# A change to a kernel

A Trainium2 kernel in Tile for eight cores. Each change is traced through the code before it is run; then its result is given, and at the end why.

## The inputs

From the reference program:

~~~python
kernel_name = 'mk_conv_attn_hybrid_d2_conv_nhwc96_b0d37e'
~~~

The reference program's inputs, by name, type and shape, before any split over the cores:

~~~text
x: bfloat16 [4, 64, 64, 96]
L0_conv_ln_gamma: bfloat16 [96]
L0_conv_ln_beta: bfloat16 [96]
L0_conv_W_in: bfloat16 [96, 4896]
L0_conv_b_in: bfloat16 [4896]
L0_conv_W_out: bfloat16 [96, 96]
L0_conv_b_out: bfloat16 [96]
L1_attn_Wqkv: bfloat16 [96, 288]
L1_attn_bqkv: bfloat16 [288]
L1_attn_Wff: bfloat16 [96, 96]
L1_attn_bff: bfloat16 [96]
L1_ffn_W1: bfloat16 [384, 96]
L1_ffn_b1: bfloat16 [384]
L1_ffn_W2: bfloat16 [96, 384]
L1_ffn_b2: bfloat16 [96]
~~~

## The kernel

This version passes the check below. Lines that stand in the diff are not repeated here, as marked.

~~~python
import numpy as np
import ml_dtypes
import concourse.bass as bass
from concourse import mybir
from concourse.libnrt import get_dma_mask_from_physical, logical_to_physical_core_id
from concourse.libnrt import PhysicalAddress
BF = mybir.dt.bfloat16
F32 = mybir.dt.float32
F16 = mybir.dt.float16
U16 = mybir.dt.uint16
# ... lines 11 to 16 stand in the diff
CH = 512
NCH = T // CH
NG = 4
GRP = 512
MAGIC = float(3 * 2 ** 30)
def input_shard_spec():
    return {"x": (("core_a", "core_b"), None, None, None)}
def _tables():
    bf = np.zeros((128, 128 + 144 + 96 + 96 + 64 + 96 + 64 * 12), np.float32)
    off = {}
    pos = 0
    def put(name, arr):
        nonlocal pos
        off[name] = (pos, arr.shape[0], arr.shape[1])
        bf[: arr.shape[0], pos:pos + arr.shape[1]] = arr
        pos += arr.shape[1]
    put("ident", np.eye(128, dtype=np.float32))
    ind = np.zeros((128, 144), np.float32)
    for cg in range(3):
        for p in range(128):
            ind[p, cg * 48 + cg * 16 + p // 8] = 1.0
    put("ind", ind)
    j = -1.0 / 96.0
    jhi = float(np.float32(j).astype(ml_dtypes.bfloat16))
    put("jhi", np.full((96, 96), jhi, np.float32))
    put("jlo", np.full((96, 96), j - jhi, np.float32))
    oh = np.zeros((96, 64), np.float32)
    for k in range(8):
        oh[:, k * 8 + k] = 1.0
    put("oh", oh)
    hm = np.zeros((96, 96), np.float32)
    for h in range(6):
        hm[h * 16:(h + 1) * 16, h * 16:(h + 1) * 16] = 0.25
    put("hm", hm)
    sel = np.zeros((8, 8 * 96), np.float32)
    for k in range(8):
        sel[k, k * 96:(k + 1) * 96] = 1.0
    put("sel", sel)
    f = np.zeros((96, 288), np.float32)
    f[:, 0:96] = np.eye(96) - 1.0 / 96.0
    for c in range(96):
        g = c // 3
        f[g * 3:(g + 1) * 3, 96 + c] = 1.0 / 3.0
    f[:, 192:288] = np.eye(96)
    return bf.astype(ml_dtypes.bfloat16), off, f
def kernel(tc, ins, outs):
    nc = tc.nc
    out = outs[0]
    x = ins["x"]
# ... lines 66 to 71 stand in the diff
        tc.sbuf_pool(name="work", bufs=2) as wp,
    ):
        yo = cp.tile([H, NG * GRP], BF, name="yo")
        s1o = cp.tile([C, C], BF, name="s1o")
        gath = cp.tile([128, 8, NG, 384], BF, name="gath")
        with tc.collective(
# ... lines 78 to 100 stand in the diff
        o, r, n = off[name]
        return tabs[0:r, o:o + n]
    ident = K("ident")
    i96 = ident[0:C, 0:C]
    hb_sp = nc.sync.partition_id() % 2
    hb_pe = nc.tensor.partition_id() % 2
    NW = 3 * H + 3 * 768
    W = cp.tile([C + 1, NW], BF, name="W")
    b_in2 = b_in.rearrange("(o n) -> o n", o=1)
    big_in = W_in[:, 3 * C:].rearrange("c (k n) -> c k n", k=3)
    big_b = b_in2[:, 3 * C:].rearrange("c (k n) -> c k n", k=3)
    for base, dst in ((2 * C, 0), (0, H)):
        nc.sync.dma_start(out=W[0:C, dst:dst + H], in_=W_in[:, bass.ds(hb_sp * H + base, H)])
        nc.sync.dma_start(out=W[C:C + 1, dst:dst + H], in_=b_in2[:, bass.ds(hb_sp * H + base, H)])
    Wv = W[:, 3 * H:].rearrange("c (k n) -> c k n", k=3)
    nc.sync.dma_start(out=Wv[0:C], in_=big_in[:, :, bass.ds(hb_sp * 768, 768)])
    nc.sync.dma_start(out=Wv[C:C + 1], in_=big_b[:, :, bass.ds(hb_sp * 768, 768)])
# ... lines 118 to 132 stand in the diff
    nc.gpsimd.dma_start(out=Wqkv[C:C + 1, :], in_=ins["L1_attn_bqkv"].rearrange("(o n) -> o n", o=1))
    Wff = cp.tile([C, C], BF, name="Wff")
# ... lines 135 to 161 stand in the diff
    ysb = cp.tile([H, 2, NG * GRP], BF, name="ysb")
    tsb = cp.tile([C, NG * GRP], BF, name="tsb")
    M = cp.tile([C + 1, C], BF, name="M")
    W1T = cp.tile([C, 3, 128], F16, name="W1T")
    W2T = cp.tile([128, 3, C], F16, name="W2T")
    b1f = cp.tile([128, 3], F32, name="b1f")
    b2h = cp.tile([128, C], F16, name="b2h")
    WqT = cp.tile([C, C + 1], BF, name="WqT")
    s1 = cp.tile([C, C], BF, name="s1")
    n1 = cp.tile([C, C], BF, name="n1")
    e97 = cp.tile([1, C + 1], BF, name="e97")
    nc.vector.memset(e97[:], 0.0)
    nc.vector.memset(e97[:, C:C + 1], 1.0)
# ... lines 175 to 198 stand in the diff
    ):
        scan_phase(**{k: v for k, v in locals().items()})
    with tc.psum_pool(name="pst", bufs=1) as pst:
        tail_phase(**{k: v for k, v in locals().items() if k not in ("psb", "psm")})
# ... lines 203 to 308 stand in the diff
        for cg in range(3):
            nc.sync.dma_start(out=dbc[:, cg, :],
# ... lines 311 to 349 stand in the diff
        for arm in tc.SwitchCoreId([ET.Pool], n=128):
            r = arm.logical % 8
# ... lines 352 to 461 stand in the diff
~~~

## The check

Each version is built for the chip and then run in the instruction-level simulator with its race detector on. The run must end, and the outputs must be finite and agree with the reference within bounds. A version can fail by a data race, a semaphore race, a deadlock, NaN or inf, wrong values, a read of memory that it has not written, or a refusal by the build. The simulator fills memory that was never written with NaN and refuses most reads of bytes that still belong to an earlier tile. Tile gives a tile its slot at its first write; tiles of one tag take their slots in the order in which the code first writes them, while other ready work may be reordered; a deadlock over slots is found when the kernel is built. The race detector takes semaphore waits and drains, with what follows from them, as order. Queue order serves between TensorE's matmuls and transposes, except in the row-tile case below; on another engine it does not order a compute instruction's write after an earlier compute instruction's read, whatever the distance. It also counts as data races, when nothing orders them, two engines on one PSUM bank and 32-partition quadrant, reads included; two matmuls from different row tiles of one tiling mode into one bank and quadrant; and two Pool instructions in which different Q7 cores both read or both write the same 16 partitions, the cores being counted from each operand's start partition. A wait on an engine's compute instruction covers its earlier compute instructions. Most reads of SBUF or PSUM bytes last written under another tensor's name are refused, padding included.

## Change 1, to the kernel above

~~~diff
--- before.py
+++ after.py
@@ -11,6 +11,8 @@
 AL = mybir.AluOpType
 AF = mybir.ActivationFunctionType
 ET = mybir.EngineType
+LNEXP = "natural_log_exp_and_others"
+NU = 24
 C = 96
 H = 48
 T = 4096
@@ -66,6 +68,8 @@
     tab, off, ftab = _tables()
     tab_d = nc.inline_tensor(tab, name="tab_bf")
     ftab_d = nc.inline_tensor(ftab, name="tab_f32")
+    one_d = (nc.inline_tensor(np.ones((1, T), ml_dtypes.bfloat16), name="one_bf"),
+             nc.inline_tensor(np.ones((1, T), np.float16), name="one_hf"))
     W_in, b_in = ins["L0_conv_W_in"], ins["L0_conv_b_in"]
     with (
         tc.sbuf_pool(name="const", bufs=1) as cp,
@@ -78,23 +82,24 @@
             replica_groups=[list(range(8))],
             shared_outs=[yo[:], s1o[:], gath[:]],
             sems=6 + NG,
-        ) as cc:
-            body(nc, tc, cc, ins, out, x, tab, off, tab_d, ftab_d, W_in, b_in,
+        ) as cc, tc.manual_schedule():
+            body(nc, tc, cc, ins, out, x, tab, off, tab_d, ftab_d, one_d, W_in, b_in,
                  cp, wp, yo, s1o, gath)
 def peer(arm, rank):
     logical = arm.logical - arm.logical % 8 + rank
     phys = logical_to_physical_core_id(logical, arm.node_id_4)
     pa = PhysicalAddress.from_phys(phys, node_id=arm.node_id_4)
     return pa, get_dma_mask_from_physical(arm.pa.phys, phys)
-def body(nc, tc, cc, ins, out, x, tab, off, tab_d, ftab_d, W_in, b_in,
+def body(nc, tc, cc, ins, out, x, tab, off, tab_d, ftab_d, one_d, W_in, b_in,
          cp, wp, yo, s1o, gath):
-    nc.scalar.preload_act_table_set("natural_log_exp_and_others")
+    nc.scalar.preload_act_table_set(LNEXP)
+    tabs = cp.tile([128, tab.shape[1]], BF, name="tabs")
+    nc.sync.dma_start(out=tabs[:, 0:128], in_=tab_d[:, 0:128])
     xt = cp.tile([128, 8, 4, C], BF, name="xt")
     xv = x.rearrange("b h w c -> (b h w) c").rearrange("(m p j) c -> p m j c", p=128, j=4)
-    for i, eng in enumerate((nc.sync, nc.scalar, nc.sync, nc.scalar)):
+    for i, eng in enumerate((nc.scalar, nc.sync, nc.scalar, nc.sync)):
         eng.dma_start(out=xt[:, 2 * i:2 * i + 2], in_=xv[:, 2 * i:2 * i + 2])
-    tabs = cp.tile([128, tab.shape[1]], BF, name="tabs")
-    nc.gpsimd.dma_start(out=tabs[:], in_=tab_d[:, :])
+    nc.scalar.dma_start(out=tabs[:, 128:], in_=tab_d[:, 128:])
     ftabs = cp.tile([C, 288], F32, name="ftabs")
     nc.gpsimd.dma_start(out=ftabs[:], in_=ftab_d[:, :])
     def K(name):
@@ -118,15 +123,25 @@
     nc.sync.dma_start(out=W[0:C, 2 * H:3 * H], in_=W_in[:, bass.ds(hb_sp * H + C, H)])
     nc.sync.dma_start(out=W[C:C + 1, 2 * H:3 * H], in_=b_in2[:, bass.ds(hb_sp * H + C, H)])
     AO, BO, CO = 3 * H, 3 * H + 768, 3 * H + 1536
+    xT = cp.tile([C + 1, T], BF, name="xT")
+    xn = cp.tile([C + 1, T], F16, name="xn")
+    ua = cp.tile([C + 1, NG * GRP], BF, name="ua")
+    nc.gpsimd.dma_start(out=xT[C:C + 1, :], in_=one_d[0][:, :])
+    nc.gpsimd.dma_start(out=xn[C:C + 1, :], in_=one_d[1][:, :])
     gam8 = cp.tile([8, C], BF, name="gam8")
-    nc.scalar.dma_start(out=gam8[:], in_=ins["L0_conv_ln_gamma"].rearrange("(o n) -> o n", o=1).to_broadcast([8, C]))
+    nc.gpsimd.dma_start(out=gam8[:], in_=ins["L0_conv_ln_gamma"].rearrange("(o n) -> o n", o=1).to_broadcast([8, C]))
     betab = cp.tile([C, 1], BF, name="betab")
-    nc.scalar.dma_start(out=betab[:], in_=ins["L0_conv_ln_beta"].rearrange("(n o) -> n o", o=1))
-    Wo = cp.tile([H, 2, C], BF, name="Wo")
-    nc.sync.dma_start(out=Wo[:, 0, :], in_=ins["L0_conv_W_out"][bass.ds(hb_sp * H, H), :])
-    nc.sync.dma_start(out=Wo[:, 1, :], in_=ins["L0_conv_W_out"][bass.ds(H - hb_sp * H, H), :])
+    nc.gpsimd.dma_start(out=betab[:], in_=ins["L0_conv_ln_beta"].rearrange("(n o) -> n o", o=1))
+    w1 = cp.tile([128, 3, C], BF, name="w1")
+    nc.gpsimd.dma_start(out=w1[:], in_=ins["L1_ffn_W1"].rearrange("(b p) c -> p b c", p=128))
+    w2 = cp.tile([C, 384], BF, name="w2")
+    nc.gpsimd.dma_start(out=w2[:], in_=ins["L1_ffn_W2"][:, :])
+    b1 = cp.tile([128, 3, 1], BF, name="b1")
+    nc.gpsimd.dma_start(out=b1[:], in_=ins["L1_ffn_b1"].rearrange("(b p o) -> p b o", p=128, o=1))
+    b2 = cp.tile([128, C], BF, name="b2")
+    nc.gpsimd.dma_start(out=b2[:], in_=ins["L1_ffn_b2"].rearrange("(o n) -> o n", o=1).to_broadcast([128, C]))
     Ib = cp.tile([C + 1, C], BF, name="Ib")
-    nc.vector.tensor_copy(Ib[0:C, :], i96)
+    nc.gpsimd.dma_start(out=Ib[0:C, :], in_=tab_d[0:C, 0:C])
     nc.gpsimd.dma_start(out=Ib[C:C + 1, :], in_=ins["L0_conv_b_out"].rearrange("(o n) -> o n", o=1))
     Wqkv = cp.tile([C + 1, 288], BF, name="Wqkv")
     nc.gpsimd.dma_start(out=Wqkv[0:C, :], in_=ins["L1_attn_Wqkv"][:, :])
@@ -135,27 +150,17 @@
     nc.gpsimd.dma_start(out=Wff[:], in_=ins["L1_attn_Wff"][:, :])
     bff = cp.tile([1, C], BF, name="bff")
     nc.gpsimd.dma_start(out=bff[:], in_=ins["L1_attn_bff"].rearrange("(o n) -> o n", o=1))
-    w1 = cp.tile([128, 3, C], BF, name="w1")
-    nc.gpsimd.dma_start(out=w1[:], in_=ins["L1_ffn_W1"].rearrange("(b p) c -> p b c", p=128))
-    w2 = cp.tile([C, 384], BF, name="w2")
-    nc.gpsimd.dma_start(out=w2[:], in_=ins["L1_ffn_W2"][:, :])
-    b1 = cp.tile([128, 3, 1], BF, name="b1")
-    nc.gpsimd.dma_start(out=b1[:], in_=ins["L1_ffn_b1"].rearrange("(b p o) -> p b o", p=128, o=1))
-    b2 = cp.tile([128, C], BF, name="b2")
-    nc.gpsimd.dma_start(out=b2[:], in_=ins["L1_ffn_b2"].rearrange("(o n) -> o n", o=1).to_broadcast([128, C]))
+    nc.gpsimd.dma_start(out=ua[C:C + 1, :], in_=one_d[0][:, 0:NG * GRP])
+    Wo = cp.tile([H, 2, C], BF, name="Wo")
+    nc.sync.dma_start(out=Wo[:, 0, :], in_=ins["L0_conv_W_out"][bass.ds(hb_sp * H, H), :])
+    nc.sync.dma_start(out=Wo[:, 1, :], in_=ins["L0_conv_W_out"][bass.ds(H - hb_sp * H, H), :])
     eps = cp.tile([128, 2], F32, name="eps")
     nc.vector.memset(eps[:, 0:1], 1e-5)
     nc.vector.memset(eps[:, 1:2], 1e-3)
-    ones = cp.tile([128, 128], BF, name="ones")
+    ones = cp.tile([128, 512], BF, name="ones")
     nc.vector.memset(ones[:], 1.0)
     onef = cp.tile([1, C], F32, name="onef")
     nc.vector.memset(onef[:], 1.0)
-    xT = cp.tile([C + 1, T], BF, name="xT")
-    xn = cp.tile([C + 1, T], F16, name="xn")
-    ua = cp.tile([C + 1, NG * GRP], BF, name="ua")
-    nc.gpsimd.memset(xT[C:C + 1, :], 1.0)
-    nc.gpsimd.memset(xn[C:C + 1, :], 1.0)
-    nc.gpsimd.memset(ua[C:C + 1, :], 1.0)
     du = cp.tile([C, T + 1], F16, name="du")
     nc.vector.memset(du[:, 0:1], 0.0)
     gd = cp.tile([H, T], F16, name="gd")
@@ -175,24 +180,31 @@
     def q_mul(ap16):
         u = ap16.bitcast(U16)
         nc.vector.tensor_scalar(u, u, MAGIC, MAGIC, AL.add, AL.subtract)
-    def norm(src, dst, n, alloc, evac):
-        zc = alloc([C, n], "zc")
-        nc.tensor.matmul(zc[:], i96, src, start=True, stop=False)
-        nc.tensor.matmul(zc[:], K("jhi"), src, start=False, stop=False)
-        nc.tensor.matmul(zc[:], K("jlo"), src, start=False, stop=True)
-        sq = wp.tile([C, n], BF, name="sq2")
-        nc.scalar.activation(sq[:], zc[:], AF.Square)
-        zs = wp.tile([C, n], BF, name="zs")
-        evac(zs[:], zc[:])
-        vs = alloc([1, n], "vv")
-        nc.tensor.matmul(vs[:], ones[0:C, 0:1], sq[:], start=True, stop=True)
-        lv = wp.tile([1, n], F32, name="lv2")
-        nc.scalar.activation(lv[:], vs[:], AF.Ln, bias=eps[0:1, 0:1], scale=1.0 / 96.0)
-        rf = wp.tile([1, n], F32, name="rf2")
-        nc.scalar.activation(rf[:], lv[:], AF.Exp, scale=-0.5)
-        rb = alloc([C, n], "rb")
-        nc.tensor.matmul(rb[:], onef[:], rf[:], start=True, stop=True)
-        nc.vector.tensor_tensor(dst, zs[:], rb[:], AL.mult)
+    def norm(src, dst, n, alloc, between):
+        hold = {}
+        def one():
+            zc = alloc([C, n], "zc")
+            nc.tensor.matmul(zc[:], i96, src, start=True, stop=False)
+            nc.tensor.matmul(zc[:], K("jhi"), src, start=False, stop=False)
+            nc.tensor.matmul(zc[:], K("jlo"), src, start=False, stop=True)
+            hold["sq"] = sq = wp.tile([C, n], BF, name="sq2")
+            nc.scalar.activation(sq[:], zc[:], AF.Square)
+            hold["zs"] = zs = wp.tile([C, n], BF, name="zs")
+            nc.vector.tensor_copy(zs[:], zc[:])
+        def two():
+            vs = alloc([1, n], "vv")
+            nc.tensor.matmul(vs[:], ones[0:C, 0:1], hold["sq"][:], start=True, stop=True)
+            lv = wp.tile([1, n], F32, name="lv2", bufs=1)
+            nc.scalar.activation(lv[:], vs[:], AF.Ln, bias=eps[0:1, 0:1], scale=1.0 / 96.0)
+            hold["rf"] = rf = wp.tile([1, n], F16, name="rf2")
+            nc.scalar.activation(rf[:], lv[:], AF.Exp, scale=-0.5)
+        def three():
+            rb = alloc([C, n], "rb")
+            nc.tensor.matmul(rb[:], oneh[0:1, 0:C], hold["rf"][:], start=True, stop=True)
+            nc.vector.tensor_tensor(dst, hold["zs"][:], rb[:], AL.mult)
+        return one, two, three
+    oneh = cp.tile([1, C], F16, name="oneh")
+    nc.vector.memset(oneh[:], 1.0)
     with (
         tc.psum_pool(name="psb", bufs=2) as psb,
         tc.psum_pool(name="psm", bufs=1) as psm,
@@ -203,106 +215,105 @@
 def scan_phase(nc, tc, cc, ins, cp, wp, psb, psm, yo, s1o, xt, K, ident, i96, hb_pe, W, AO, BO, CO,
                gam8, betab, Wo, Ib, Wqkv, Wff, bff, w1, w2, b1, b2, eps, ones, xT, xn, ua, du, gd, ysb, tsb,
                M, W1T, W2T, b1f, b2h, WqT, s1, n1, e97, q_mul, norm, ftabs, **_):
-    def big(name):
-        return psb.tile([128, 2, CH], F32, name=name, tag="big")
-    def misc(shape, dt, name):
+    def big(shape, dt, name):
+        return psb.tile(shape, dt, name=name, tag="big")
+    def misc(shape, name, dt=F32):
         return psm.tile(shape, dt, name=name, tag="misc", bufs=2)
-    def ytile(shape, name):
-        return psm.tile(shape, F32, name=name, tag="y", bufs=1)
+    def warm(n):
+        p = misc([128, CH], "warm")
+        for _ in range(n):
+            nc.tensor.matmul(p[:], ones[:, 0:128], ones[:], start=True, stop=True)
+    warm(7)
     bst = cp.tile([C, 8, 6], F32, name="bst")
     for m in range(8):
-        tp = psb.tile([C, 4, 128], BF, name="tp", tag="big") if m % 2 else misc([C, 4, 128], BF, "tp")
+        tp = big([C, 4, 128], BF, "tp") if m % 2 else misc([C, 4, 128], "tp", BF)
         for j in range(4):
             nc.tensor.transpose(tp[:, j, :], xt[:, m, j, :], ident)
         nc.vector.bn_stats(bst[:, m, :], tp[:].rearrange("c j p -> c (j p)"))
         nc.scalar.copy(xT[0:C, m * CH:(m + 1) * CH].rearrange("c (p j) -> c j p", j=4), tp[:])
+    warm(8)
     st = cp.tile([C, 8], F32, name="st")
     nc.vector.bn_aggr(st[:, 0:2], bst[:].rearrange("c a b -> c (a b)"))
     nc.vector.scalar_tensor_tensor(st[:, 1:2], st[:, 0:1], st[:, 0:1], st[:, 1:2], AL.mult, AL.add)
-    gs = misc([C, 2], F32, "gs")
+    gs = misc([C, 2], "gs")
     nc.tensor.matmul(gs[:], ftabs[:, 96:192], st[:, 0:2], start=True, stop=True)
     nc.vector.tensor_copy(st[:, 2:4], gs[:])
     nc.vector.scalar_tensor_tensor(st[:, 4:5], st[:, 2:3], st[:, 2:3], st[:, 3:4], AL.mult, AL.subtract)
     nc.scalar.activation(st[:, 5:6], st[:, 4:5], AF.Ln, bias=eps[0:C, 0:1], scale=-1.0)
     nc.scalar.activation(st[:, 6:7], st[:, 5:6], AF.Exp, scale=-0.5)
     W1 = cp.tile([C + 1, C], F16, name="Wcen")
+    nc.vector.scalar_tensor_tensor(st[:, 7:8], st[:, 2:3], -1.0, st[:, 6:7], AL.mult, AL.mult)
     nc.vector.tensor_scalar(W1[0:C, :], ftabs[:, 0:96], st[:, 6:7], None, AL.mult)
-    nc.vector.scalar_tensor_tensor(st[:, 7:8], st[:, 2:3], -1.0, st[:, 6:7], AL.mult, AL.mult)
-    po = misc([1, C], F32, "po")
+    po = misc([1, C], "po")
     nc.tensor.matmul(po[:], st[:, 7:8], ftabs[:, 0:96], start=True, stop=True)
     nc.vector.tensor_copy(W1[C:C + 1, :], po[:])
     selg = cp.tile([8, 8, C], F16, name="selg")
-    nc.vector.tensor_tensor(selg[:], K("sel").rearrange("p (a b) -> p a b", a=8),
+    nc.gpsimd.tensor_tensor(selg[:], K("sel").rearrange("p (a b) -> p a b", a=8),
                             gam8[:, None, :].to_broadcast([8, 8, C]), AL.mult)
     betaf = cp.tile([C, 1], F32, name="betaf")
-    nc.vector.tensor_copy(betaf[:], betab[:])
-    z = cp.tile([C, T], F16, name="z")
+    nc.gpsimd.tensor_copy(betaf[:], betab[:])
     oh = K("oh").rearrange("p (a b) -> p a b", a=8)
-    last_exp = [None]
-    def layer_norm(lo, hi):
-        vs = psm.tile([8, CH], F32, name="vs", tag="kv", bufs=1)
-        for m in range(lo, hi):
-            zp = misc([C, CH], F32, "zp")
-            nc.tensor.matmul(zp[:], W1[:], xT[:, m * CH:(m + 1) * CH], start=True, stop=True)
-            nc.vector.tensor_copy(z[:, m * CH:(m + 1) * CH], zp[:])
-            sq = wp.tile([C, CH], BF, name="sq")
-            nc.scalar.activation(sq[:], zp[:], AF.Square)
-            nc.tensor.matmul(vs[:], oh[:, m, :], sq[:], start=(m == lo), stop=(m == hi - 1))
-        lv = wp.tile([8, CH], F32, name="lv", bufs=1)
-        nc.scalar.activation(lv[:], vs[:], AF.Ln, bias=eps[0:8, 1:2], scale=1.0 / 96.0)
-        rf = wp.tile([8, CH], F16, name="rf", bufs=1)
-        last_exp[0] = nc.scalar.activation(rf[:], lv[:], AF.Exp, scale=-0.5)
-        for m in range(lo, hi):
-            rb = misc([C, CH], F32, "rb")
-            nc.tensor.matmul(rb[:], selg[:, m, :], rf[:], start=True, stop=True)
-            sl = slice(m * CH, (m + 1) * CH)
-            nc.vector.tensor_tensor(xn[0:C, sl], z[:, sl], rb[:], AL.mult)
-            nc.vector.tensor_scalar(xn[0:C, sl], xn[0:C, sl], betaf[:], None, AL.add)
-            dup = misc([C, CH], F32, "dup")
-            nc.tensor.matmul(dup[:], W[:, 0:C], xn[:, sl], start=True, stop=True)
-            nc.scalar.copy(du[:, m * CH + 1:(m + 1) * CH + 1], dup[:])
-    def gates():
-        for m in range(8):
-            sl = slice(m * CH, (m + 1) * CH)
-            gp = misc([H, CH], F32, "gp")
-            nc.tensor.matmul(gp[:], W[:, C:C + H], xn[:, sl], start=True, stop=True)
-            gsb = wp.tile([H, CH], F16, name="gsb")
-            sg = nc.scalar.activation(gsb[:], gp[:], AF.Sigmoid)
-            tc.add_manual_dep(sg.ins, last_exp[0].ins.name,
-                              mybir.DependencyInfo(mybir.DependencyClass.NoSync, mybir.DependencyReason.DATA),
-                              reason="one activation table switch")
-            nc.vector.tensor_tensor(gd[:, sl], gsb[:], du[0:H, m * CH + 1:(m + 1) * CH + 1], AL.mult)
-    def post_weights():
-        w1h = cp.tile([128, 3, C], F16, name="w1h")
-        nc.vector.tensor_copy(w1h[:], w1[:])
-        q_mul(w1h[:])
-        w1b = cp.tile([128, 3, C], BF, name="w1b")
-        nc.vector.tensor_copy(w1b[:], w1h[:])
-        w2h = cp.tile([C, 384], F16, name="w2h")
-        nc.vector.tensor_copy(w2h[:], w2[:])
-        q_mul(w2h[:])
-        w2b = cp.tile([C, 384], BF, name="w2b")
-        nc.vector.tensor_copy(w2b[:], w2h[:])
-        for b in range(3):
-            tp = misc([C, 128], BF, "tw1")
-            nc.tensor.transpose(tp[:], w1b[:, b, :], ident)
-            nc.vector.tensor_copy(W1T[:, b, :], tp[:])
-            tp2 = misc([128, C], BF, "tw2")
-            nc.tensor.transpose(tp2[:], w2b[:, b * 128:(b + 1) * 128], i96)
-            nc.vector.tensor_copy(W2T[:, b, :], tp2[:])
-        b1h = cp.tile([128, 3], F16, name="b1h")
-        nc.vector.tensor_copy(b1h[:], b1[:, :, 0])
-        q_mul(b1h[:])
-        nc.vector.tensor_copy(b1f[:], b1h[:])
-        nc.vector.tensor_copy(b2h[:], b2[:])
-        q_mul(b2h[:])
-        tq = misc([C, C + 1], BF, "tq")
+    vs = psm.tile([8, CH], F32, name="vs", tag="kv", bufs=1)
+    for i in range(4):
+        zp = big([C, 2, CH], F32, "zp")
+        for j in range(2):
+            m = 2 * i + j
+            nc.tensor.matmul(zp[:, j, :], W1[:], xT[:, m * CH:(m + 1) * CH], start=True, stop=True)
+        sq = wp.tile([C, 2, CH], BF, name="sq")
+        nc.scalar.activation(sq[:], zp[:], AF.Square)
+        nc.vector.tensor_copy(xn[0:C, 2 * i * CH:2 * (i + 1) * CH].rearrange("c (a b) -> c a b", a=2), zp[:])
+        for j in range(2):
+            m = 2 * i + j
+            nc.tensor.matmul(vs[:], oh[:, m, :], sq[:, j, :], start=(m == 0), stop=(m == 7))
+    warm(6)
+    lv = wp.tile([8, CH], F32, name="lv", bufs=1)
+    nc.scalar.activation(lv[:], vs[:], AF.Ln, bias=eps[0:8, 1:2], scale=1.0 / 96.0)
+    rf = wp.tile([8, CH], F16, name="rf", bufs=1)
+    nc.scalar.activation(rf[:], lv[:], AF.Exp, scale=-0.5)
+    w1h = cp.tile([128, 3, C], F16, name="w1h")
+    w1b = cp.tile([128, 3, C], BF, name="w1b")
+    w2h = cp.tile([C, 384], F16, name="w2h")
+    w2b = cp.tile([C, 384], BF, name="w2b")
+    b1h = cp.tile([128, 3], F16, name="b1h")
+    for h_, o_ in ((w1h[:], w1[:]), (w2h[:], w2[:]), (b1h[:], b1[:, :, 0]), (b2h[:], b2[:])):
+        nc.vector.tensor_copy(h_, o_)
+    for h_ in (w1h, w2h, b1h, b2h):
+        q_mul(h_[:])
+    nc.vector.tensor_copy(w1b[:], w1h[:])
+    nc.vector.tensor_copy(w2b[:], w2h[:])
+    nc.vector.tensor_copy(b1f[:], b1h[:])
+    def weights(b):
+        tp = misc([C, 128], "tw1", BF)
+        nc.tensor.transpose(tp[:], w1b[:, b, :], ident)
+        nc.scalar.copy(W1T[:, b, :], tp[:])
+        tp2 = misc([128, C], "tw2", BF)
+        nc.tensor.transpose(tp2[:], w2b[:, b * 128:(b + 1) * 128], i96)
+        nc.scalar.copy(W2T[:, b, :], tp2[:])
+    def wq():
+        tq = misc([C, C + 1], "tq", BF)
         nc.tensor.transpose(tq[:], Wqkv[:, 0:C], ident[0:C + 1, 0:C + 1])
-        nc.vector.tensor_copy(WqT[:], tq[:])
-    ind = K("ind").rearrange("p (a b) -> p a b", a=3)
-    prev = [None, None, None]
-    xTv = xT[:].rearrange("c (k h w) -> c k h w", h=2, w=256)
-    def chunk(m):
+        nc.scalar.copy(WqT[:], tq[:])
+    def scale(m):
+        sl = slice(m * CH, (m + 1) * CH)
+        rb = misc([C, CH], "rb")
+        nc.tensor.matmul(rb[:], selg[:, m, :], rf[:], start=True, stop=True)
+        nc.vector.tensor_tensor(xn[0:C, sl], xn[0:C, sl], rb[:], AL.mult)
+        eng = nc.vector if m == 0 else nc.gpsimd
+        eng.tensor_scalar(xn[0:C, sl], xn[0:C, sl], 1.0, betaf[:], AL.mult, AL.add)
+    def delta(m):
+        sl = slice(m * CH, (m + 1) * CH)
+        dup = misc([C, CH], "dup")
+        nc.tensor.matmul(dup[:], W[:, 0:C], xn[:, sl], start=True, stop=True)
+        nc.scalar.copy(du[:, m * CH + 1:(m + 1) * CH + 1], dup[:])
+    def gate(m):
+        sl = slice(m * CH, (m + 1) * CH)
+        gp = misc([H, CH], "gp")
+        nc.tensor.matmul(gp[:], W[:, C:C + H], xn[:, sl], start=True, stop=True)
+        gsb = wp.tile([H, CH], F16, name="gsb")
+        nc.scalar.activation(gsb[:], gp[:], AF.Sigmoid)
+        nc.vector.tensor_tensor(gd[:, sl], gsb[:], du[0:H, m * CH + 1:(m + 1) * CH + 1], AL.mult)
+    rows = {}
+    def spread(m):
         c0 = m * CH
         dbc = wp.tile([128, 3, CH], F16, name="dbc")
         ubc = wp.tile([128, 3, CH], F16, name="ubc")
@@ -311,39 +322,48 @@
                               in_=du[cg * 16:(cg + 1) * 16, c0:c0 + CH].rearrange("(a o) t -> a o t", o=1).to_broadcast([16, 8, CH]))
             nc.sync.dma_start(out=ubc[:, cg, :],
                               in_=du[H + cg * 16:H + (cg + 1) * 16, c0 + 1:c0 + 1 + CH].rearrange("(a o) t -> a o t", o=1).to_broadcast([16, 8, CH]))
-        yp = ytile([H, CH], "yp")
-        for cg in range(3):
-            def proj(base, name):
-                p = big(name)
-                for sh in range(2):
-                    o = base + cg * 256 + sh
-                    nc.tensor.matmul(p[:, sh, :], W[:, o:o + 255:2], xn[:, c0:c0 + CH], start=True, stop=True)
-                sb = wp.tile([128, 2, CH], F16, name=name + "s")
-                nc.scalar.copy(sb[:], p[:])
-                return sb
-            a_s = proj(AO, "pa")
-            b_s = proj(BO, "pb")
-            ap_ = wp.tile([128, 2, CH], F16, name="ap_")
-            nc.vector.tensor_tensor(ap_[:], a_s[:], dbc[:, cg:cg + 1, :].to_broadcast([128, 2, CH]), AL.mult)
-            bp_ = wp.tile([128, 2, CH], F16, name="bp_")
-            nc.gpsimd.tensor_tensor(bp_[:], b_s[:], ubc[:, cg:cg + 1, :].to_broadcast([128, 2, CH]), AL.mult)
-            c_s = proj(CO, "pc")
-            g = wp.tile([128, 2, CH], BF, name="g%d" % cg)
+        rows[m] = dbc, ubc
+    ind = K("ind").rearrange("p (a b) -> p a b", a=3)
+    xTv = xT[:].rearrange("c (k h w) -> c k h w", h=2, w=256)
+    a_s, b_s, c_s, ap_, bp_, g_, cg_, yp_ = ({} for _ in range(8))
+    def proj(k):
+        m, cg = divmod(k, 3)
+        c0 = m * CH
+        for base, name, dst, bufs in ((AO, "pa", a_s, 3), (BO, "pb", b_s, 3), (CO, "pc", c_s, 4)):
+            p = big([128, 2, CH], F32, name)
             for sh in range(2):
-                init = 0.0 if m == 0 else prev[cg][:, sh, CH - 1:CH]
-                nc.vector.tensor_tensor_scan(g[:, sh, :], ap_[:, sh, :], bp_[:, sh, :], init, AL.mult, AL.add)
-            prev[cg] = g
-            cgp = wp.tile([128, 2, CH], BF, name="cgp")
-            eng = nc.gpsimd if (m * 3 + cg) % 2 == 0 else nc.vector
-            eng.tensor_tensor(cgp[:], c_s[:], g[:], AL.mult)
-            for sh in range(2):
-                nc.tensor.matmul(yp[:], ind[:, cg, :], cgp[:, sh, :],
-                                 start=(cg == 0 and sh == 0), stop=(cg == 2 and sh == 1))
-        return yp
-    def finish(m, yp):
+                o = base + cg * 256 + sh
+                nc.tensor.matmul(p[:, sh, :], W[:, o:o + 255:2], xn[:, c0:c0 + CH], start=True, stop=True)
+            dst[k] = wp.tile([128, 2, CH], F16, name=name + "s", bufs=bufs)
+            nc.scalar.copy(dst[k][:], p[:])
+    def mul_a(k):
+        m, cg = divmod(k, 3)
+        ap_[k] = wp.tile([128, 2, CH], F16, name="ap_")
+        nc.vector.tensor_tensor(ap_[k][:], a_s.pop(k)[:], rows[m][0][:, cg:cg + 1, :].to_broadcast([128, 2, CH]), AL.mult)
+    def mul_b(k):
+        m, cg = divmod(k, 3)
+        bp_[k] = wp.tile([128, 2, CH], F16, name="bp_", bufs=3)
+        nc.gpsimd.tensor_tensor(bp_[k][:], b_s.pop(k)[:], rows[m][1][:, cg:cg + 1, :].to_broadcast([128, 2, CH]), AL.mult)
+    def scan(k, sh):
+        if sh == 0:
+            g_[k] = wp.tile([128, 2, CH], BF, name="g%d" % (k % 3))
+        init = 0.0 if k < 3 else g_[k - 3][:, sh, CH - 1:CH]
+        nc.vector.tensor_tensor_scan(g_[k][:, sh, :], ap_[k][:, sh, :], bp_[k][:, sh, :], init, AL.mult, AL.add)
+    def mul_c(k):
+        cg_[k] = wp.tile([128, 2, CH], BF, name="cgp", bufs=3)
+        eng = nc.vector if k % 3 == 0 else nc.gpsimd
+        eng.tensor_tensor(cg_[k][:], c_s.pop(k)[:], g_[k][:], AL.mult)
+    def total(k):
+        m, cg = divmod(k, 3)
+        if cg == 0:
+            yp_[m] = psm.tile([H, CH], F32, name="yp", tag="y", bufs=1)
+        for sh in range(2):
+            nc.tensor.matmul(yp_[m][:], ind[:, cg, :], cg_[k][:, sh, :],
+                             start=(cg == 0 and sh == 0), stop=(cg == 2 and sh == 1))
+    def finish(m):
         c0 = m * CH
         nc.vector.tensor_tensor(ysb[:, :, m * 256:(m + 1) * 256],
-                                yp[:].rearrange("c (h w) -> c h w", h=2),
+                                yp_[m][:].rearrange("c (h w) -> c h w", h=2),
                                 gd[:, c0:c0 + CH].rearrange("c (h w) -> c h w", h=2), AL.mult)
     def send(idx, k0, k1):
         cs = slice(k0 * 256, k1 * 256)
@@ -352,110 +372,165 @@
             pa, mask = peer(arm, r ^ 1)
             cc.remote_dma(yo[:, cs], ysb[:, 1 - r % 2, cs], remote_sem=cc.sems[idx],
                           pid=pa.pnc, routing_id=pa.rid, dma_engine_mask=mask)
+    def arrive(idx, k0, k1):
+        cs = slice(k0 * 256, k1 * 256)
         cc.wait_inc(cc.sems[idx], 16, acquire=[yo[:, cs]])
+    kvp = [None]
     def post(k0, k1):
         n = (k1 - k0) * 256
         cs = slice(k0 * 256, k1 * 256)
-        tp = misc([C, n], F32, "tps")
-        nc.tensor.matmul(tp[:], Ib[:], xTv[:, k0:k1, bass.ds(hb_pe, 1), :], start=True, stop=False)
-        nc.tensor.matmul(tp[:], Wo[:, 0, :], ysb[:, bass.ds(hb_pe, 1), cs], start=False, stop=False)
-        nc.tensor.matmul(tp[:], Wo[:, 1, :], yo[:, cs], start=False, stop=True)
-        nc.scalar.copy(tsb[:, cs], tp[:])
-        norm(tsb[:, cs], ua[0:C, cs], n, lambda sh, nm: misc(sh, F32, nm), nc.vector.tensor_copy)
-        kvt = big("kvt")
         nt = n // 128
-        for s in range(nt):
-            nc.tensor.matmul(kvt[:, s // 2, (s % 2) * 192:(s % 2) * 192 + 192],
-                             ua[:, k0 * 256 + s * 128:k0 * 256 + (s + 1) * 128], Wqkv[:, C:3 * C], start=True, stop=True)
-        kvs = wp.tile([128, 2, 384], BF, name="kvs")
-        nc.scalar.copy(kvs[:, 0:nt // 2, :], kvt[:, 0:nt // 2, 0:384])
-        for s in range(nt):
-            kk = kvs[:, s // 2, (s % 2) * 192:(s % 2) * 192 + 96]
-            vv = kvs[:, s // 2, (s % 2) * 192 + 96:(s % 2) * 192 + 192]
-            nc.tensor.matmul(kvp[:], vv, kk, start=(k0 == 0 and s == 0), stop=(k1 == 8 and s == nt - 1))
-    layer_norm(0, 2)
-    yp0 = chunk(0)
-    layer_norm(2, 8)
-    gates()
-    finish(0, yp0)
-    post_weights()
-    kvp = psm.tile([C, C], F32, name="kvp", tag="kv", bufs=1)
-    finish(1, chunk(1))
-    finish(2, chunk(2))
-    send(0, 0, 2)
-    finish(3, chunk(3))
-    post(0, 2)
-    finish(4, chunk(4))
-    send(1, 2, 4)
-    finish(5, chunk(5))
-    post(2, 4)
-    finish(6, chunk(6))
-    send(2, 4, 6)
-    finish(7, chunk(7))
-    send(3, 6, 8)
-    post(4, 6)
-    post(6, 8)
-    nc.vector.tensor_tensor(s1[:], kvp[:], K("hm"), AL.mult)
+        hold = {}
+        def first():
+            tp = misc([C, n], "tps")
+            nc.tensor.matmul(tp[:], Ib[:], xTv[:, k0:k1, bass.ds(hb_pe, 1), :], start=True, stop=False)
+            nc.tensor.matmul(tp[:], Wo[:, 0, :], ysb[:, bass.ds(hb_pe, 1), cs], start=False, stop=False)
+            nc.tensor.matmul(tp[:], Wo[:, 1, :], yo[:, cs], start=False, stop=True)
+            nc.scalar.copy(tsb[:, cs], tp[:])
+        def kv():
+            kvs = hold["kvs"] = wp.tile([128, 4, 192], BF, name="kvs")
+            for q in range(nt // 2):
+                kvt = misc([128, 384], "kvt")
+                for s in range(2):
+                    o = k0 * 256 + (2 * q + s) * 128
+                    nc.tensor.matmul(kvt[:, s * 192:(s + 1) * 192], ua[:, o:o + 128], Wqkv[:, C:3 * C],
+                                     start=True, stop=True)
+                nc.scalar.copy(kvs[:, 2 * q:2 * q + 2, :], kvt[:].rearrange("p (s e) -> p s e", s=2))
+        def outer():
+            if kvp[0] is None:
+                kvp[0] = psm.tile([C, C], F32, name="kvp", tag="kv", bufs=1)
+            kvs = hold["kvs"]
+            for s in range(nt):
+                nc.tensor.matmul(kvp[0][:], kvs[:, s, 96:192], kvs[:, s, 0:96],
+                                 start=(k0 == 0 and s == 0), stop=(k1 == 8 and s == nt - 1))
+        return [first, *norm(tsb[:, cs], ua[0:C, cs], n, misc, None), kv, outer]
+    jobs = {}
+    def at(slot, fn, *args):
+        jobs.setdefault(slot, []).append((fn, args))
+    for m in range(2, 8):
+        at(m - 2, scale, m)
+    for m in range(2, 8):
+        at(m - 1, delta, m)
+        at(3 * m - 3, spread, m)
+    for m in range(8):
+        at(m, gate, m)
+    for b in range(3):
+        at(8 + b, weights, b)
+    at(11, wq)
+    at(7, nc.scalar.preload_act_table_set, LNEXP)
+    plan = [(0, 0, 2, 8), (1, 2, 4, 14), (2, 4, 6, 20), (3, 6, 7, 23), (4, 7, 8, 25)]
+    for idx, k0, k1, s0 in plan:
+        at(s0, send, idx, k0, k1)
+        at(s0 + 1, arrive, idx, k0, k1)
+        for i, fn in enumerate(post(k0, k1)):
+            at(s0 + 2 + i, fn)
+    scale(0)
+    delta(0)
+    spread(0)
+    scale(1)
+    delta(1)
+    proj(0)
+    proj(1)
+    spread(1)
+    mul_b(0)
+    mul_a(0)
+    last = max(jobs)
+    for k in range(last + 1):
+        if 0 <= k - 2 < NU:
+            total(k - 2)
+        if k + 2 < NU:
+            proj(k + 2)
+        if k < NU:
+            scan(k, 0)
+        if k + 1 < NU:
+            mul_b(k + 1)
+            mul_a(k + 1)
+        if k < NU:
+            scan(k, 1)
+        if 0 <= k - 1 < NU:
+            mul_c(k - 1)
+        if 0 <= k - 2 < NU and (k - 2) % 3 == 2:
+            finish((k - 2) // 3)
+        for fn, args in jobs.get(k, ()):
+            fn(*args)
+    nc.vector.tensor_tensor(s1[:], kvp[0][:], K("hm"), AL.mult)
     for arm in tc.SwitchCoreId([ET.Pool], n=128):
         pa, mask = peer(arm, (arm.logical % 8) ^ 1)
         cc.remote_dma(s1o[:], s1[:], remote_sem=cc.sems[5], pid=pa.pnc, routing_id=pa.rid, dma_engine_mask=mask)
     cc.wait_inc(cc.sems[5], 16, acquire=[s1o[:]])
-    n1p = misc([C, C], F32, "n1p")
+    n1p = misc([C, C], "n1p")
     nc.tensor.matmul(n1p[:], s1[:], Wff[:], start=True, stop=False)
     nc.tensor.matmul(n1p[:], s1o[:], Wff[:], start=False, stop=True)
     nc.vector.tensor_copy(n1[:], n1p[:])
-    mp = misc([C + 1, C], F32, "mp")
+    mp = misc([C + 1, C], "mp")
     nc.tensor.matmul(mp[:], WqT[:], n1[:], start=True, stop=False)
     nc.tensor.matmul(mp[:], e97[:], bff[:], start=False, stop=True)
     nc.vector.tensor_copy(M[:], mp[:])
 def tail_phase(nc, tc, cc, out, cp, wp, pst, gath, i96, tsb, ua, M, W1T, W2T, b1f, b2h, q_mul, norm, **_):
-    for grp in range(NG):
+    ov = out.rearrange("b h w c -> b (h w c)").rearrange("b (k h q e) -> b k h q e", k=8, h=2, q=64)
+    def alloc(shape, name):
+        return pst.tile(shape, F32, name=name)
+    def group(grp):
         gs_ = slice(grp * GRP, (grp + 1) * GRP)
-        t2p = pst.tile([C, GRP], F32, name="t2p")
-        nc.tensor.matmul(t2p[:], i96, tsb[:, gs_], start=True, stop=False)
-        nc.tensor.matmul(t2p[:], M[:], ua[:, gs_], start=False, stop=True)
-        t2 = wp.tile([C, GRP], BF, name="t2")
-        nc.scalar.copy(t2[:], t2p[:])
+        t2 = wp.tile([C, GRP], BF, name="t2", bufs=3)
         xq = wp.tile([C, GRP], F16, name="xq")
-        norm(t2[:], xq[:], GRP, lambda sh, nm: pst.tile(sh, F32, name=nm), nc.vector.tensor_copy)
-        q_mul(xq[:])
-        h1 = wp.tile([128, 3, GRP], F16, name="h1", bufs=1)
-        h2 = wp.tile([128, 3, GRP], F16, name="h2")
-        for b in range(3):
-            hp = pst.tile([128, GRP], F32, name="hp", bufs=2)
-            nc.tensor.matmul(hp[:], W1T[:, b, :], xq[:], start=True, stop=True)
-            nc.scalar.copy(h1[:, b, :], hp[:])
-            nc.vector.tensor_scalar(h2[:, b, :], h1[:, b, :], b1f[:, b:b + 1], 0.0, AL.add, AL.max)
-        q_mul(h2[:])
-        yq = pst.tile([128, 4, C], F32, name="yq")
-        for j in range(4):
+        hold = {}
+        def start():
+            t2p = alloc([C, GRP], "t2p")
+            nc.tensor.matmul(t2p[:], i96, tsb[:, gs_], start=True, stop=False)
+            nc.tensor.matmul(t2p[:], M[:], ua[:, gs_], start=False, stop=True)
+            nc.scalar.copy(t2[:], t2p[:])
+        one, two, three = norm(t2[:], xq[:], GRP, alloc, None)
+        def quant():
+            three()
+            q_mul(xq[:])
+        def hidden():
+            h1 = wp.tile([128, 3, GRP], F16, name="h1", bufs=1)
+            h2 = hold["h2"] = wp.tile([128, 3, GRP], F16, name="h2")
             for b in range(3):
-                nc.tensor.matmul(yq[:, j, :], h2[:, b, j:GRP:4], W2T[:, b, :], start=(b == 0), stop=(b == 2))
-        y1 = wp.tile([128, 4, C], F16, name="y1")
-        nc.scalar.copy(y1[:], yq[:])
-        y2 = wp.tile([128, 4, C], F16, name="y2")
-        nc.vector.tensor_tensor(y2[:], y1[:], b2h[:, None, :].to_broadcast([128, 4, C]), AL.add)
-        rs = pst.tile([128, 4, C], F32, name="rs")
-        for j in range(4):
-            nc.tensor.matmul(rs[:, j, :], t2[:, j:GRP:4], i96, start=True, stop=True)
-        fin = wp.tile([128, 384], BF, name="fin", bufs=4)
-        nc.vector.tensor_tensor(fin[:].rearrange("p (a b) -> p a b", a=4), rs[:], y2[:], AL.add)
-        sem = cc.sems[6 + grp]
-        ov = out.rearrange("b h w c -> b (h w c)").rearrange("b (k h q e) -> b k h q e", k=8, h=2, q=64)
-        for arm in tc.SwitchCoreId([ET.Pool], n=128):
-            r = arm.logical % 8
-            if r == 0:
-                cnt = 0
-                for s in range(1, 8):
-                    ps = logical_to_physical_core_id(arm.logical + s, arm.node_id_4)
-                    cnt += bin(get_dma_mask_from_physical(ps, arm.pa.phys)).count("1")
-                cc.wait_inc(sem, cnt, acquire=[gath[:]])
-                for s in range(8):
-                    src = fin[:] if s == 0 else gath[:, s, grp, :]
-                    for kk in range(2):
-                        nc.gpsimd.dma_start(out=ov[s // 2, 2 * grp + kk, s % 2],
-                                            in_=src[kk * 64:(kk + 1) * 64, :])
-            else:
-                pa, mask = peer(arm, 0)
-                cc.remote_dma(gath[:, r, grp, :], fin[:], remote_sem=sem,
-                              pid=pa.pnc, routing_id=pa.rid, dma_engine_mask=mask)
+                hp = pst.tile([128, GRP], F32, name="hp", bufs=2)
+                nc.tensor.matmul(hp[:], W1T[:, b, :], xq[:], start=True, stop=True)
+                nc.scalar.copy(h1[:, b, :], hp[:])
+                nc.vector.tensor_scalar(h2[:, b, :], h1[:, b, :], b1f[:, b:b + 1], 0.0, AL.add, AL.max)
+            q_mul(h2[:])
+        def final():
+            h2 = hold["h2"]
+            yq = alloc([128, 4, C], "yq")
+            for j in range(4):
+                for b in range(3):
+                    nc.tensor.matmul(yq[:, j, :], h2[:, b, j:GRP:4], W2T[:, b, :], start=(b == 0), stop=(b == 2))
+            y1 = wp.tile([128, 4, C], F16, name="y1")
+            nc.scalar.copy(y1[:], yq[:])
+            rs = alloc([128, 4, C], "rs")
+            for j in range(4):
+                nc.tensor.matmul(rs[:, j, :], t2[:, j:GRP:4], i96, start=True, stop=True)
+            y2 = wp.tile([128, 4, C], F16, name="y2")
+            nc.vector.tensor_tensor(y2[:], y1[:], b2h[:, None, :].to_broadcast([128, 4, C]), AL.add)
+            fin = hold["fin"] = wp.tile([128, 384], BF, name="fin", bufs=4)
+            nc.vector.tensor_tensor(fin[:].rearrange("p (a b) -> p a b", a=4), rs[:], y2[:], AL.add)
+        def ship():
+            fin = hold["fin"]
+            sem = cc.sems[6 + grp]
+            for arm in tc.SwitchCoreId([ET.Pool, ET.SP], n=128):
+                r = arm.logical % 8
+                if r == 0:
+                    cnt = 0
+                    for s in range(1, 8):
+                        ps = logical_to_physical_core_id(arm.logical + s, arm.node_id_4)
+                        cnt += bin(get_dma_mask_from_physical(ps, arm.pa.phys)).count("1")
+                    cc.wait_inc(sem, cnt, acquire=[gath[:]])
+                    for s in range(8):
+                        src = fin[:] if s == 0 else gath[:, s, grp, :]
+                        for kk in range(2):
+                            nc.sync.dma_start(out=ov[s // 2, 2 * grp + kk, s % 2],
+                                              in_=src[kk * 64:(kk + 1) * 64, :])
+                else:
+                    pa, mask = peer(arm, 0)
+                    cc.remote_dma(gath[:, r, grp, :], fin[:], remote_sem=sem,
+                                  pid=pa.pnc, routing_id=pa.rid, dma_engine_mask=mask)
+        return [start, one, two, quant, hidden, final, ship]
+    stages = [group(grp) for grp in range(NG)]
+    for step in range(NG + 6):
+        for grp in range(NG):
+            if 0 <= step - grp < 7:
+                stages[grp][step - grp]()
~~~

### Trace

1. The hunks in order.
   - Constants `LNEXP` and `NU = 24`.
   - Inline ones tensors `one_d`.
   - `tc.manual_schedule()` entered around `body`.
   - `tabs` loaded in two column ranges, with the `xt` queues swapped.
   - Ones rows of `xT`, `xn`, `ua` and the identity in `Ib` now arrive by DMA; weight loads are reordered; `ones` becomes [128, 512].
   - `norm` becomes three closures with `rf2` in F16 and a new `oneh`.
   - The scan phase becomes a software pipeline over k = 0..23 with a `jobs` table; `z` is removed; pool depths change; a fifth send uses `sems[4]`.
   - The tail becomes seven stages per group, skewed over steps, with `t2` at `bufs=3` and output DMAs on `nc.sync`.

2. Semaphores. `sems=6 + NG` gives 10. `plan` uses 0..4, `s1o` uses 5, the gather uses 6..9. Each of 0..4 receives one remote DMA and one `wait_inc(..., 16, ...)`. Index 4 is new and met by nothing else. Sends stand at slots 8, 14, 20, 23, 25 and waits one slot later, so both cores of a pair send before they wait. No crossing here.

3. Are the bytes sent ready? `finish(m)` runs at k = 3m+4. `send(0, 0, 2)` at 8 needs m = 1, at 7. `send(2, 4, 6)` at 20 needs m = 5, at 19. `send(4, 7, 8)` at 25 needs m = 7, at 25, and jobs follow `finish` in the loop body. Every send follows its writes to `ysb`.

4. PSUM. `big` is 2 × 2 banks, `misc` 2, `y` 1, `kv` 1: eight. The tail has `t2p`, `zc`, `vv`, `rb`, `hp` × 2, `yq`, `rs`: eight. `yp` for m is first written at k = 3m+2 and the previous `finish` is at 3m+1. `vs` is read by Ln before `kvp` first appears in slot 15. `zp` is read by both ScalarE and VectorE; the Trainium skill's PSUM page says such reads collide in hardware, but Tile orders same-bank accesses by two engines. `kvt` holds two `start=True` matmuls in disjoint columns; the second clears bits, not data, and neither accumulates further.

5. New operands and first writers. `xn[C:C+1]`, `xT[C:C+1]` and `ua[C:C+1]` come from `one_d` in matching dtypes. `Ib[0:C]` comes from `tab_d[0:C, 0:C]`, which is the identity. `tabs` columns 0:128 and 128: together cover the table. The gpsimd operands (among them `K("sel")`, `gam8`, `xn`, `betaf`, `c_s`, `g_`) are all SBUF. `oneh` and `rf` are both F16 in one matmul. The warm matmuls read only `ones`, memset beforehand. Values match the old algebra: centred output lands in `xn`, is multiplied by `rb`, then gets beta.

6. Scan pipeline slots, run by hand.
   - `pas`, 3 slots: `proj(k+2)` at k needs a_s(k-1), read at loop k-2.
   - `pcs`, 4 slots: needs c_s(k-2), read by `mul_c` at loop k-1.
   - `ap_`, 2 slots: ap(k+1) at loop k needs ap(k-1), last scanned at loop k-1.
   - `cgp`, 3 slots: cg(k-1) at loop k needs cg(k-4), totalled at loop k-2.
   - `dbc`, 2 slots: `spread(m)` at slot 3m-3 needs rows of m-2, last read at loop 3m-5.
   - `g`, 2 per name: g(k) needs g(k-6), read by scan k-3.

   For k = 0, k = 12 and k = 23 these inequalities hold, so the freeing reads precede in code order.

7. Dependencies. For m = 2, `scale` is at slot 0, `delta` at 1, `gate` at 2, `spread` at 3, and `proj(6)` at k = 4. For m = 7, `scale` is at slot 5, `delta` at 6, `gate` at 7, `spread` at 18, and `proj(21)` at k = 19. All in order.

8. Space. The const pool's printed tiles sum to about 105280 bytes with 32-byte padding. The work pool sums to 102400 with the new depths. Together 207680, against about 208 KiB: about 5,100 bytes left. It fits, narrowly.

9. Tail slots. The loop is `for step in range(NG + 6)`, then `for grp in range(NG)`, calling stage `step - grp`.
   - `zs`, 2 slots: zs(2) is written at step 3 by `one` of group 2; zs(0) is read at step 3 by `quant` of group 0, which comes first. It closes on the inner order.
   - `xq` and `h2`, 2 slots, live for one step.
   - `fin` has 4.

   Does `t2`, with 3 slots, close likewise? `nc.scalar.copy(t2[:], t2p[:])` is stage 0: groups 0, 1, 2, 3 write at steps 0, 1, 2, 3. The last reader is `nc.tensor.matmul(rs[:, j, :], t2[:, j:GRP:4], i96, ...)` in `final`, stage 5. t2(0) is therefore read until step 5, while t2(3) is first written at step 3 and must take t2(0)'s slot.

10. Follow that on the queues. At step 3 the ScalarE copy into t2(3) waits for rs(0). rs(0) follows the `yq` matmuls of group 0, which read h2(0). h2(0) is made from h1(0), written by `nc.scalar.copy(h1[:, b, :], hp[:])` at step 4, behind the waiting copy on ScalarE. The Trainium skill's TensorE page states ScalarE's queue is strict FIFO. With code order kept, the cycle is: t2(3) copy → rs(0) → h2(0) → h1(0) copy → t2(3) copy. A scheduler free to take other ready ScalarE work first would issue the h1 copies and escape. `tc.manual_schedule()` is what this change enters, and its name says that written order stands.

11. Gather. `wait_inc` with `acquire=[gath[:]]` precedes the sync DMAs, and the switch now names Pool and SP. `gath` and `fin` reads are tracked through the acquire. The wait names the same count as before.

12. Weighing. Slots, banks, semaphores and first writes close everywhere but `t2`. There, four groups are live at once over three slots, with the freeing read two steps later. Under code order this is a cycle on every core, met when the kernel is built. The remaining doubt is whether the manual schedule lets ready work pass. The forecast is a deadlock over slots.

Verdict before the run: it deadlocks (chance of passing: 36 in 100).

### Result

The version deadlocked.

~~~text
concourse.bass_interp.DeadlockException: Deadlock detected!
Tile t2_2133 (needed by I-2190, InstTensorCopy from kernel.py::482) is waiting for a slot of tag 't2' (without tag= or offset=, a tile's tag is its name) of pool 'work' (bufs=3); all of that tag's slots are held by t2_2127, t2_2129, t2_2131.
Tile hp_2201 (needed by I-2202, InstMatmult from kernel.py::492) is waiting for a slot of tag 'hp' (without tag= or offset=, a tile's tag is its name) of pool 'pst' (bufs=2); all of that tag's slots are held by hp_2193, hp_2197.
If the tiles on a line above must be live at the same time, raise bufs= for their tag or give some of them another tag.
Core 0, ins I-2195, InstTensorCopy from kernel.py::493 deadlocked waiting for instruction I-2190, InstTensorCopy from kernel.py::482 to start in instruction I-2195
Core 0, ins I-2196, InstTensorScalarPtr from kernel.py::494 deadlocked waiting for instruction I-2195, InstTensorCopy from kernel.py::493 to complete in instruction I-2196
Core 0, ins I-2199, InstTensorCopy from kernel.py::493 deadlocked waiting for instruction I-2195, InstTensorCopy from kernel.py::493 to start in instruction I-2199
Core 0, ins I-2200, InstTensorScalarPtr from kernel.py::494 deadlocked waiting for instruction I-2199, InstTensorCopy from kernel.py::493 to complete in instruction I-2200
Core 0, ins I-2200, InstTensorScalarPtr from kernel.py::494 deadlocked waiting for instruction I-2196, InstTensorScalarPtr from kernel.py::494 to start in instruction I-2200
Core 0, ins I-2203, InstTensorCopy from kernel.py::493 deadlocked waiting for instruction I-2202, InstMatmult from kernel.py::492 to complete in instruction I-2203
Core 0, ins I-2203, InstTensorCopy from kernel.py::493 deadlocked waiting for instruction I-2199, InstTensorCopy from kernel.py::493 to start in instruction I-2203
Core 0, ins I-2204, InstTensorScalarPtr from kernel.py::494 deadlocked waiting for instruction I-2200, InstTensorScalarPtr from kernel.py::494 to start in instruction I-2204
[cut]
~~~

## Trying a fix

Steps 9 and 10 found it: t2_2133 is group 3's t2, with its three slots held by t2_2127, t2_2129 and t2_2131; I-2195 is the h1 copy behind waiting I-2190. Four live groups need four slots, which keeps the skew and the manual schedule.

~~~diff
--- before.py
+++ after.py
@@ -473,5 +473,5 @@
     def group(grp):
         gs_ = slice(grp * GRP, (grp + 1) * GRP)
-        t2 = wp.tile([C, GRP], BF, name="t2", bufs=3)
+        t2 = wp.tile([C, GRP], BF, name="t2", bufs=4)
         xq = wp.tile([C, GRP], F16, name="xq")
         hold = {}
~~~

With four slots for NG = 4 groups no t2 ever waits for a slot, so I-2190 can start and the h1 copies free the hp slots. The other tail tags close by the skew. The slot costs 1024 bytes per partition against the about 5,100 that step 8 leaves. The doubt left is a race or a value error that the deadlock hid, the F16 rf2 ahead of q_mul included. Chance of passing: 80 in 100.

The patched version passed the check.

The run confirms that a fourth `t2` slot cures the fault for the check, and that the values, including the F16 `rf2` ahead of `q_mul`, stay within bounds; the patched version was not run on a chip. No order is added, and no overlap or part of the change is given up. The price is 1024 bytes per partition, which leaves about 4,100 on step 8's totals.

## Why change 1 failed

The deciding rule has two halves. The first is the slot behaviour: when all of its tag's slots are held, a tile waits until an earlier one of its tag is released. The second is what the message shows: under `tc.manual_schedule()` the written order on the engine stands.

Before the change, one group's `rs` matmuls came in the code before the write of any later group's `t2`. The read that frees a slot then never depended on work written behind the waiting tile, so sharing slots was harmless.

On a chip. The build stops while the instructions are being ordered, so no program exists and nothing reaches a chip.

The trace in hindsight. Steps 9 and 10 decided it, and they hold: the write that needs a slot comes two steps before the read that frees one, and that read depends on work behind the waiting copy.

Step 10 left open whether `tc.manual_schedule()` keeps written order. The message's waits for an earlier instruction to start fit that reading. The patched version, which changes nothing but the slot count, passes, so the remaining slots, banks, semaphores and the space satisfy the check as steps 2 to 9 expected. The `hp` line was not foreseen, but it follows from the same cycle. Step 11 is wrong on one point: `acquire=[gath[:]]` covers reads of `gath` only, and the read of `fin` is ordered by Tile after the VectorE write on the same core. The slip has no part in the deadlock.

To carry over. When a loop of groups is skewed into stages in a fixed issue order, count for each tag the steps from a tile's first write to its last read. If a new tile's write comes before the read that frees its slot, and that read is itself queued behind the write or depends on work queued behind it, `bufs` is too small.
